# A change to a kernel

A Trainium2 kernel in Tile. Each change is traced through the code before it is run; then its result is given, and at the end why.

## The inputs

From the reference program:

~~~python
kernel_name = 'mk_hybrid_d1_jaxref_r8_bd9ab5'
~~~

The reference program's inputs, by name, type and shape:

~~~text
L0_attn_a_x: float32 [4, 1024, 256]
L0_attn_a_lora_start_indices: int32 [4]
L0_attn_a_Wq: float32 [256, 256]
L0_attn_a_Aq: float32 [4, 16, 256]
L0_attn_a_Bq: float32 [4, 256, 16]
L0_attn_a_Wk: float32 [256, 256]
L0_attn_a_Ak: float32 [4, 16, 256]
L0_attn_a_Bk: float32 [4, 256, 16]
L0_attn_a_Wv: float32 [256, 256]
L0_attn_a_Av: float32 [4, 16, 256]
L0_attn_a_Bv: float32 [4, 256, 16]
L0_attn_a_Wo: float32 [256, 256]
L0_attn_a_Ao: float32 [4, 16, 256]
L0_attn_a_Bo: float32 [4, 256, 16]
L0_attn_b_w_in: float32 [256, 1288]
L0_attn_b_conv_w: float32 [768, 4]
L0_attn_b_conv_b: float32 [768]
L0_attn_b_dt_bias: float32 [8]
L0_attn_b_A_log: float32 [8]
L0_attn_b_D: float32 [8]
L0_attn_b_norm_w: float32 [512]
L0_attn_b_w_out: float32 [512, 256]
L0_ffn_Wr: float32 [256, 4]
L0_ffn_br: float32 [4]
L0_ffn_Wg: float32 [4, 256, 1024]
L0_ffn_Wu: float32 [4, 256, 1024]
L0_ffn_Wd: float32 [4, 1024, 256]
~~~

## The kernel

This version passes the check below. Parts that the changes do not touch are left out, as marked.

~~~python
import math
from contextlib import ExitStack
import numpy as np
import concourse.bass as bass
import concourse.tile as tile
from concourse import mybir
from concourse._compat import with_exitstack
F32 = mybir.dt.float32
I32 = mybir.dt.int32
AF = mybir.ActivationFunctionType
ALU = mybir.AluOpType
AX = mybir.AxisListType
P = 128
NB, SEQ, D = 4, 1024, 256
NBLK = SEQ // P
NH, DK = 16, 16
HG = NH // 4
NLORA, RANK = 4, 16
LR = NLORA * RANK
NE, DFF = 4, 1024
DIN, DST, DCONV, NMH, HD = 512, 128, 4, 8, 64
NCC = (DIN + 2 * DST) // P
# ... lines 23 to 28 stand in the diff
    shape[axis] = n
    return a.to_broadcast(shape)
@with_exitstack
def hybrid_block(ctx: ExitStack, tc: tile.TileContext, t, out: bass.AP):
    nc = tc.nc
    keep = ctx.enter_context(tc.tile_pool(name="keep", bufs=1))
    psum = ctx.enter_context(tc.tile_pool(name="psum", bufs=2, space=bass.MemoryType.PSUM))
    def ps2(name):
# ... lines 37 to 47 stand in the diff
    eps = keep.tile([P, 1], F32, tag="eps", name="eps")
# ... lines 49 to 74 stand in the diff
        nc.scalar.activation(rstd, mv[:, :, 1], AF.Sqrt, bias=eps)
        nc.vector.reciprocal(rstd, rstd)
        for i in range(n):
# ... lines 78 to 90 stand in the diff
        neg_qk, neg_kq, sel = amats[:, 0, :], amats[:, 1, :], amats[:, 2, :]
        rope = pa.tile([P, NBLK, 2, DK], F32, tag="rope", name="rope")
        nc.scalar.dma_start(rope, t["rope"].rearrange("(n p) w e -> p n w e", p=P))
        wqkv = pa.tile([P, 2, HG * 192], F32, tag="wqkv", name="wqkv")
        nc.scalar.dma_start(wqkv, t["w_qkv"].rearrange("(k p) o -> p k o", p=P))
        a_qkv = pa.tile([LR, 3, D], F32, tag="a_qkv", name="a_qkv")
        nc.scalar.dma_start(a_qkv, t["a_qkv"])
        bt_qkv = pa.tile([LR, HG, 3, 64], F32, tag="bt_qkv", name="bt_qkv")
        nc.scalar.dma_start(bt_qkv, t["b_qkv"])
        bt_o = pa.tile([LR, D], F32, tag="bt_o", name="bt_o")
        nc.scalar.dma_start(bt_o, t["b_o"])
        a_o = pa.tile([LR, HG, 4, 32], F32, tag="a_o", name="a_o")
        nc.vector.memset(a_o, 0.0)
        nc.scalar.dma_start(
            a_o.rearrange("q c j e -> q (c j) e")[:, :, 0:DK], t["a_o"].rearrange("q (h e) -> q h e", e=DK)
        )
        wo = pa.tile([P, HG, D], F32, tag="wo", name="wo")
        nc.vector.memset(wo, 0.0)
        for j in range(4):
            nc.scalar.dma_start(
                wo[32 * j : 32 * j + DK, :, :], t["w_o"].rearrange("(c j e) o -> j e c o", c=HG, j=4)[j]
            )
        starts_i = pa.tile([LR, NLORA], I32, tag="starts_i", name="starts_i")
        nc.scalar.dma_start(starts_i, t["starts"].partition_broadcast(LR))
        owner = pa.tile([LR, 1], F32, tag="owner", name="owner")
        nc.scalar.dma_start(owner, t["owner"])
        starts = pa.tile([LR, NLORA], F32, tag="starts", name="starts")
        nc.vector.tensor_copy(starts, starts_i)
        below = pa.tile([LR, NB, NLORA], F32, tag="below", name="below")
        for b in range(NB):
            nc.vector.tensor_single_scalar(below[:, b, :], starts, float(b), op=ALU.is_le)
        ids = pa.tile([LR, NB], F32, tag="ids", name="ids")
        nc.vector.tensor_reduce(ids, below, axis=AX.X, op=ALU.add)
        nc.vector.tensor_scalar(ids, ids, -1.0, 0.0, op0=ALU.add, op1=ALU.max)
        msk = pa.tile([LR, NB], F32, tag="msk", name="msk")
        nc.vector.tensor_scalar(msk, ids, owner[:, 0:1], None, op0=ALU.is_equal)
        qks, vs = [], []
        for i in range(2):
            qk = pa.tile([P, NBLK, 2, 4, 32], F32, tag=f"qk{i}", name=f"qk{i}")
            v = pa.tile([P, NBLK, 4, 32], F32, tag=f"v{i}", name=f"v{i}")
            nc.gpsimd.memset(qk, 0.0)
            nc.gpsimd.memset(v, 0.0)
            nc.vector.memset(qk[:, :, 1, :, DK : DK + 1], 1.0)
            nc.vector.memset(v[:, :, :, DK : DK + 1], 1.0)
            qks.append(qk)
            vs.append(v)
        def merge(b):
            btm = pa.tile([LR, HG, 3, 64], F32, tag="btm", name=f"btm_{b}")
            btmo = pa.tile([LR, D], F32, tag="btmo", name=f"btmo_{b}")
            nc.vector.tensor_scalar_mul(btm, bt_qkv, msk[:, b : b + 1])
            nc.vector.tensor_scalar_mul(btmo, bt_o, msk[:, b : b + 1])
            weff = pa.tile([P, 2, HG * 192], F32, tag="weff", name=f"weff_{b}")
            for k in range(2):
                pm = ps2(f"merge_{b}_{k}")
                for h in range(2):
                    for w in range(3):
                        nc.tensor.matmul(
                            pm[:, h, 0:384].rearrange("p (c w e) -> p c w e", c=2, w=3)[:, :, w, :],
# ... lines 149 to 153 left out
                nc.vector.tensor_tensor(
# ... lines 155 to 157 left out
                    ALU.add,
                )
            weffo = pa.tile([P, HG, D], F32, tag="weffo", name=f"weffo_{b}")
            pm = ps2(f"mergeo_{b}")
            for c in range(HG):
                nc.tensor.matmul(
                    pm[:, c // 2, (c % 2) * D : (c % 2 + 1) * D],
# ... lines 165 to 169 left out
            nc.vector.tensor_tensor(
                weffo.rearrange("p (h c) o -> p h (c o)", h=2), pm, wo.rearrange("p (h c) o -> p h (c o)", h=2), ALU.add
            )
            return weff, weffo
        def transpose_heads(src, which, tag, name):
            dst = pa.tile([P, SEQ], F32, tag=tag, name=f"{tag}_{name}", bufs=2)
            for g in range(2):
                pt = ps1(f"{tag}_{name}_{g}")
                for i in range(4):
                    nc.tensor.transpose(
                        pt[:, i * P : (i + 1) * P],
                        src[:, 4 * g + i, which, :, :].rearrange("p j e -> p (j e)"),
                        ident,
                    )
                evacuate(g, dst[:, g * 512 : (g + 1) * 512], pt)
            return dst
        def project(b, c, xT, weff, qk, v):
            for bp in range(NBLK // 2):
                blks = slice(2 * bp, 2 * bp + 2)
                pp = ps1(f"qkv_{b}_{c}_{bp}").rearrange("p (n o) -> p n o", n=2)
                for i in range(2):
                    tok = slice((2 * bp + i) * P, (2 * bp + i + 1) * P)
                    for k in range(2):
                        nc.tensor.matmul(
                            pp[:, i, 0:192],
                            xT[:, k, tok],
# ... lines 196 to 201 left out
                t1 = pa.tile([P, 2, 8, DK], F32, tag="rope1", name=f"rope1_{b}_{c}_{bp}", bufs=2)
                t2 = pa.tile([P, 2, 8, DK], F32, tag="rope2", name=f"rope2_{b}_{c}_{bp}", bufs=2)
                nc.vector.tensor_tensor(t1, src, bcast(rope[:, blks, 0, :], 2, 8), ALU.mult)
# ... lines 205 to 207 left out
                for w in range(2):
                    nc.vector.tensor_tensor(
                        t2p[:, :, :, :, w], srcp[:, :, :, :, 1 - w], bcast(sinp[:, :, :, w], 2, 8), ALU.mult
                    )
                nc.gpsimd.tensor_tensor(
                    qk[:, blks].rearrange("p n q j e -> p n (q j) e")[:, :, :, 0:DK], t1, t2, ALU.add
                )
        def row_maxima(b, c, qT, kT, qk):
            mx = pa.tile([P, NBLK, 4, 2], F32, tag="mx", name=f"mx_{b}_{c}", bufs=2)
            for qb in range(NBLK):
                keys = (qb + 1) * P
                for pr in range(2):
                    for h in range((keys + 511) // 512):
                        w = min(512, keys - 512 * h)
                        sc = ps2(f"s1_{b}_{c}_{qb}_{pr}_{h}")
                        for jj in range(2):
                            r = 32 * (2 * pr + jj)
                            nc.tensor.matmul(
                                sc[:, jj, 0:w],
                                qT[r : r + DK, qb * P : (qb + 1) * P],
                                kT[r : r + DK, 512 * h : 512 * h + w],
                                start=True,
                                stop=True,
                            )
                        if 512 * h + w == keys:
                            nc.vector.tensor_tensor(
                                sc[:, :, w - P : w], sc[:, :, w - P : w], bcast(neg_qk, 1, 2), ALU.add
                            )
                        nc.vector.tensor_reduce(
                            mx[:, qb, 2 * pr : 2 * pr + 2, h], sc[:, :, 0:w], axis=AX.X, op=ALU.max
                        )
            nc.vector.tensor_single_scalar(qk[:, 0:4, 0, :, DK], mx[:, 0:4, :, 0], -1.0, op=ALU.mult)
            nc.vector.tensor_reduce(qk[:, 4:8, 0, :, DK], mx[:, 4:8, :, :], axis=AX.X, op=ALU.max, negate=True)
        def attend(b, c, qT, kT, v, oT):
            for qt in range(2):
                acc = ps1(f"acc_{b}_{c}_{qt}")
                nkc = 4 * (qt + 1)
                for kc in range(nkc):
                    off = max(0, kc * P - qt * 512)
                    for pr in range(2):
                        sc = ps2(f"s2_{b}_{c}_{qt}_{kc}_{pr}")
                        for jj in range(2):
                            r = 32 * (2 * pr + jj)
                            nc.tensor.matmul(
                                sc[:, jj, off:512],
                                kT[r : r + DK + 1, kc * P : (kc + 1) * P],
                                qT[r : r + DK + 1, qt * 512 + off : (qt + 1) * 512],
                                start=True,
                                stop=True,
                            )
                        if kc >= 4 * qt:
                            diag = sc[:, :, off : off + P]
                            nc.vector.tensor_tensor(diag, diag, bcast(neg_kq, 1, 2), ALU.add)
                        pe = pa.tile([P, 2, 512], F32, tag="pe", name=f"pe_{b}_{c}_{qt}_{kc}_{pr}", bufs=3)
                        nc.scalar.activation(pe[:, :, off:512], sc[:, :, off:512], AF.Exp, scale=1.0 / math.sqrt(DK))
                        for jj in range(2):
                            j = 2 * pr + jj
                            nc.tensor.matmul(
                                acc[32 * j : 32 * j + 32, off:512],
                                v[:, kc, j, :],
                                pe[:, jj, off:512],
                                start=(kc == 0),
                                stop=(kc == nkc - 1),
                            )
                raw = pa.tile([P, 512], F32, tag="raw", name=f"raw_{b}_{c}_{qt}", bufs=2)
                nc.vector.tensor_copy(raw, acc)
                den = ps1(f"den_{b}_{c}_{qt}")
                nc.tensor.matmul(den, sel, raw, start=True, stop=True)
                inv = pa.tile([P, 512], F32, tag="inv", name=f"inv_{b}_{c}_{qt}", bufs=2)
# ... lines 277 to 287 stand in the diff
                project(b, c, xT, weff, qk, v)
# ... lines 289 to 318 stand in the diff
    nc.sync.dma_start(w_out, t["w_out"].rearrange("(k p) o -> p k o", p=P))
    norm_w = pb.tile([P, DIN // P], F32, tag="norm_w", name="norm_w")
    conv_w = pb.tile([P, NCC, DCONV], F32, tag="conv_w", name="conv_w")
    conv_b = pb.tile([P, NCC], F32, tag="conv_b", name="conv_b")
    heads = pb.tile([P, 3, NMH], F32, tag="heads", name="heads")
    nc.sync.dma_start(conv_w, t["conv_w"].rearrange("(c p) k -> p c k", p=P))
    with nc.allow_non_contiguous_dma(reason="a few per-channel scalars"):
        nc.sync.dma_start(norm_w, t["norm_w"].rearrange("(k p) -> p k", p=P))
        nc.sync.dma_start(conv_b, t["conv_b"].rearrange("(c p) -> p c", p=P))
    for i, name in enumerate(("dt_bias", "A_log", "D")):
        nc.sync.dma_start(heads[:, i, :], t[name].partition_broadcast(P))
    dt_bias, skip = heads[:, 0, :], heads[:, 2, :]
    neg_a = pb.tile([P, NMH], F32, tag="neg_a", name="neg_a")
    nc.scalar.activation(neg_a, heads[:, 1, :], AF.Exp)
# ... lines 333 to 410 stand in the diff
        q = small([4, NMH], "sp_q", name)
        p = small([4, NMH], "sp_p", name)
        nc.vector.tensor_single_scalar(e, dt, -1.0, op=ALU.mult)
        nc.vector.tensor_tensor(e, e, dt, ALU.min)
        nc.scalar.activation(e, e, AF.Exp)
        nc.vector.tensor_single_scalar(s, e, 2.0, op=ALU.add)
        nc.vector.reciprocal(s, s)
        nc.vector.tensor_tensor(s, e, s, ALU.mult)
        nc.vector.tensor_tensor(q, s, s, ALU.mult)
        nc.vector.tensor_single_scalar(p, q, 1.0 / 15.0, op=ALU.mult)
        for n in (13, 11, 9, 7, 5, 3):
            nc.vector.scalar_tensor_tensor(p, p, 1.0 / n, q, op0=ALU.add, op1=ALU.mult)
        nc.vector.scalar_tensor_tensor(p, p, 1.0, s, op0=ALU.add, op1=ALU.mult)
        nc.vector.tensor_single_scalar(dt, dt, 0.0, op=ALU.max)
# ... lines 425 to 435 stand in the diff
            for k in range(2):
                nc.tensor.matmul(
                    pp, w_in[:, k, DIN + cc * P : DIN + (cc + 1) * P], xT[:, k, :], start=(k == 0), stop=(k == 1)
                )
            raw = pb.tile([P, DCONV - 1 + TB], F32, tag="xbc", name=f"raw_{name}_{cc}", bufs=2)
            nc.gpsimd.tensor_copy(raw[:, 0 : DCONV - 1], carry[:, cc, :])
            nc.scalar.copy(raw[:, DCONV - 1 :], pp)
            if g == 0:
                nc.gpsimd.tensor_copy(carry[:, cc, :], raw[:, TB:])
            acc = work(f"xc_{name}_{cc}")
            nc.vector.tensor_scalar_mul(acc, raw[:, 0:TB], conv_w[:, cc, 0:1])
            for k in range(1, DCONV):
                nc.vector.scalar_tensor_tensor(
                    acc, raw[:, k : k + TB], conv_w[:, cc, k : k + 1], acc, op0=ALU.mult, op1=ALU.add
                )
            nc.scalar.activation(acc, acc, AF.Silu, bias=conv_b[:, cc : cc + 1])
            xc.append(acc)
        zs = []
        dt = small([4, NMH], "dt", name)
        pd = ps1(f"dt_{name}")
        for i in range(4):
            tok = slice(i * P, (i + 1) * P)
            pz = ps1(f"z_{name}_{i}")
            for k in range(2):
                nc.tensor.matmul(pz, xT[:, k, tok], w_in[:, k, 0:DIN], start=(k == 0), stop=(k == 1))
            for k in range(2):
                nc.tensor.matmul(
                    pd[:, i * NMH : (i + 1) * NMH],
                    xT[:, k, tok],
                    w_in[:, k, 2 * DIN + 2 * DST :],
                    start=(k == 0),
                    stop=(k == 1),
                )
            z = work(f"z_{name}_{i}")
            nc.scalar.activation(z, pz, AF.Silu)
            zs.append(z)
        nc.vector.tensor_tensor(
            dt, pd[:, 0 : 4 * NMH].rearrange("p (n h) -> p n h", h=NMH), bcast(dt_bias, 1, 4), ALU.add
        )
        softplus(dt, name)
        a = small([4, NMH], "a", name)
        nc.vector.tensor_tensor(a, dt, bcast(neg_a, 1, 4), ALU.mult)
        pc = ps1(f"cs_{name}")
        af = a.rearrange("p n h -> p (n h)")
        nc.tensor.matmul(pc[:, 0 : 4 * NMH], tri, af, start=True, stop=True)
        nc.tensor.matmul(pc[:, 4 * NMH : 8 * NMH], ones, af, start=True, stop=True)
        cs = small([2, 4, NMH], "cs", name)
        nc.vector.tensor_copy(cs.rearrange("p w n h -> p (w n h)"), pc[:, 0 : 8 * NMH])
        rest = small([4, NMH], "rest", name)
        nc.vector.tensor_tensor(rest, cs[:, 1], cs[:, 0], ALU.subtract)
        nc.scalar.activation(rest, rest, AF.Exp)
        ecs = small([2, 4, NMH], "ecs", name)
        nc.scalar.activation(ecs, cs, AF.Exp)
        sumsq = small([4], "sumsq", name)
        for i in range(4):
            last = g == 1 and i == 3
            tok = slice(i * P, (i + 1) * P)
            n = f"{name}_{i}"
            ms = []
            for q in range(2):
                hd = slice(4 * q, 4 * q + 4)
                au = work(f"au_{n}_{q}").rearrange("p (h l) -> p h l", h=4)
                nc.gpsimd.tensor_tensor(au, bcast(a[:, i, hd], 2, P), bcast(tri, 1, 4), ALU.mult)
                pr = ps1(f"csl_{n}_{q}")
                nc.tensor.matmul(pr, ones, au.rearrange("p h l -> p (h l)"), start=True, stop=True)
                m = work(f"m_{n}_{q}").rearrange("p (h l) -> p h l", h=4)
                nc.vector.tensor_tensor(
                    m, pr.rearrange("p (h l) -> p h l", h=4), bcast(cs[:, 0, i, hd], 2, P), ALU.subtract
                )
                nc.vector.tensor_single_scalar(m, m, 0.0, op=ALU.min)
                nc.scalar.activation(m, m, AF.Exp)
                ms.append(m)
            pg = ps1(f"g_{n}")
            nc.tensor.matmul(pg[:, 0:P], xc[4][:, tok], xc[5][:, tok], start=True, stop=True)
            gm = small([P], "gm", n)
            nc.vector.tensor_tensor(gm, pg[:, 0:P], tri, ALU.mult)
            for m in ms:
                nc.gpsimd.tensor_tensor(m, m, bcast(gm, 1, 4), ALU.mult)
            px = ps1(f"xh_{n}")
            for cc in range(4):
                nc.tensor.transpose(px[:, cc * P : (cc + 1) * P], xc[cc][:, tok], ident)
            xh = work(f"xh_{n}")
            nc.scalar.copy(xh, px)
            def per_head(w):
                return w.rearrange("p (h e) -> p h e", h=NMH)
            xdt = work(f"xdt_{n}")
            nc.vector.tensor_tensor(per_head(xdt), per_head(px), bcast(dt[:, i, :], 2, HD), ALU.mult)
            nc.gpsimd.tensor_tensor(per_head(xh), per_head(xh), bcast(skip, 2, HD), ALU.mult)
            py = ps1(f"y_{n}")
            for h in range(NMH):
                nc.tensor.matmul(
                    py[:, h * HD : (h + 1) * HD],
                    ms[h // 4][:, h % 4, :],
                    xdt[:, h * HD : (h + 1) * HD],
                    start=True,
                    stop=True,
                )
            y = work(f"yb_{n}")
            nc.vector.tensor_tensor(y, py, xh, ALU.add)
            if state is not None:
                po = ps1(f"yo_{n}")
                nc.tensor.matmul(po, xc[5][:, tok], state, start=True, stop=True)
                off = work(f"yoff_{n}")
                nc.vector.tensor_tensor(per_head(off), per_head(po), bcast(ecs[:, 0, i, :], 2, HD), ALU.mult)
                nc.gpsimd.tensor_tensor(y, y, off, ALU.add)
            nc.vector.tensor_tensor(zs[i], y, zs[i], ALU.mult)
            nc.scalar.activation(y, zs[i], AF.Square, accum_out=sumsq[:, i : i + 1])
            if not last:
                pbt = ps1(f"b_{n}")
                nc.tensor.transpose(pbt[:, 0:P], xc[4][:, tok], ident)
                bt = small([P], "bt", n)
                nc.scalar.copy(bt, pbt[:, 0:P])
# ... lines 548 to 560 stand in the diff
        for i in range(4):
            pt = ps1(f"yT_{name}_{i}")
            for k in range(4):
                nc.tensor.transpose(pt[:, k * P : (k + 1) * P], zs[i][:, k * P : (k + 1) * P], ident)
            yT = work(f"yT_{name}_{i}")
            evacuate(i, yT, pt)
            po = ps1(f"mo_{name}_{i}")
# ... lines 568 to 582 stand in the diff
    tri = (p[:, None] <= p[None, :]).astype(np.float32)
    neg = np.where(p[None, :] > p[:, None], np.float32(MASKED), np.float32(0.0))
    sel = (p[:, None] == 32 * (p[None, :] // 32) + DK).astype(np.float32)
    inv_freq = np.float32(10000.0) ** (-np.arange(0, DK, 2, dtype=np.float32) / np.float32(DK))
    ang = (np.arange(SEQ, dtype=np.float32)[:, None] * inv_freq[None, :]).astype(np.float64)
    cos, sin = np.cos(ang), np.sin(ang)
    rope = np.stack([np.stack([cos, cos], -1), np.stack([-sin, sin], -1)], 1).reshape(SEQ, 2, DK)
    return {
        "mats": np.stack([ident, tri]),
        "amats": np.stack([neg, neg.T, sel]).astype(np.float32),
        "rope": rope.astype(np.float32),
        "owner": (np.arange(LR) // RANK).astype(np.float32)[:, None],
    }
def kernel(**inputs):
    import concourse.bacc as bacc
    from concourse.bass_utils import run_bass_kernel_spmd as run
    got = {k: np.asarray(v) for k, v in inputs.items()}
    at, mb, ff = "L0_attn_a_", "L0_attn_b_", "L0_ffn_"
    arrays = {
        "x": got[at + "x"],
        "starts": got[at + "lora_start_indices"],
        "w_qkv": np.stack([got[at + "W" + n] for n in "qkv"])
        .reshape(3, HG, 64, D)
        .transpose(3, 1, 0, 2)
        .reshape(D, HG * 192),
        "a_qkv": np.stack([got[at + "A" + n] for n in "qkv"]).reshape(3, LR, D).transpose(1, 0, 2),
        "b_qkv": np.stack([got[at + "B" + n] for n in "qkv"])
        .reshape(3, NLORA, HG, 64, RANK)
        .transpose(1, 4, 2, 0, 3)
        .reshape(LR, HG, 3, 64),
        "w_o": got[at + "Wo"].T,
        "a_o": got[at + "Ao"].reshape(LR, D),
        "b_o": got[at + "Bo"].transpose(0, 2, 1).reshape(LR, D),
    }
    for n in ("w_in", "conv_w", "conv_b", "dt_bias", "A_log", "D", "norm_w", "w_out"):
        arrays[n] = got[mb + n]
    for n in ("Wr", "br", "Wg", "Wu", "Wd"):
        arrays[n] = got[ff + n]
    arrays.update(_constants())
    arrays = {f"in_{k}": np.ascontiguousarray(v) for k, v in arrays.items()}
    nc = bacc.Bacc("TRN2", target_bir_lowering=False, num_devices=1)
    t = {
        k[3:]: nc.dram_tensor(k, v.shape, mybir.dt.from_np(v.dtype), kind="ExternalInput").ap()
        for k, v in arrays.items()
    }
    out = nc.dram_tensor("out_y", (NB, SEQ, D), F32, kind="ExternalOutput").ap()
    with tile.TileContext(nc) as tc:
        hybrid_block(tc, t, out)
    r = run(nc, [arrays], core_ids=[0])
    return r.results[0]["out_y"]
~~~

## The check

Each version is built for the chip and then run in the instruction-level simulator with its race detector on. The run must end, and the outputs must be finite and agree with the reference within bounds. A version can fail by a data race, a semaphore race, a deadlock, NaN or inf, wrong values, a read of memory that it has not written, or a refusal by the build. The simulator fills memory that was never written with NaN and refuses most reads of bytes that still belong to an earlier tile. Tile gives a tile its slot at its first write; tiles of one tag take their slots in the order in which the code first writes them, while other ready work may be reordered; a deadlock over slots is found when the kernel is built.

## Change 1, to the kernel above

~~~diff
--- before.py
+++ after.py
@@ -23,6 +23,11 @@
 EPS = 1e-5
 MASKED = -1e30
 TB = 512
+NTOK = NB * SEQ
+W_ROW = 2 * D + 2
+FT = 256
+NT = NTOK // FT + NE - 1
+OOB = 1 << 24
 def bcast(ap, axis, n):
     a = ap.unsqueeze(axis)
     shape = list(a.shape)
@@ -37,11 +42,8 @@
         return psum.tile([P, 2, 512], F32, tag="two", name=name, bufs=2)
     def ps1(name):
         return psum.tile([P, 512], F32, tag="one", name=name, bufs=4)
-    x_sb = keep.tile([P, NB * NBLK, D], F32, tag="x", name="x_sb")
     mats = keep.tile([P, 2, P], F32, tag="mats", name="mats")
     nc.sync.dma_start(mats, t["mats"].rearrange("m p c -> p m c"))
-    for b in range(NB):
-        nc.sync.dma_start(x_sb[:, b * NBLK : (b + 1) * NBLK, :], t["x"][b].rearrange("(n p) d -> p n d", p=P))
     ident, tri = mats[:, 0, :], mats[:, 1, :]
     ones = keep.tile([P, P], F32, tag="ones", name="ones")
     nc.vector.memset(ones, 1.0)
@@ -49,26 +51,34 @@
     nc.vector.memset(eps, EPS)
     wr = keep.tile([P, 2, NE], F32, tag="wr", name="wr")
     br = keep.tile([P, NE], F32, tag="br", name="br")
-    rank = keep.tile([P, NE], F32, tag="rank", name="rank")
-    for e in range(NE):
-        nc.vector.memset(rank[:, e : e + 1], float(NE - e))
-    wgu = {}
-    def load_wgu(pool, e):
-        for name in ("Wg", "Wu"):
-            w = pool.tile([P, 2, DFF], F32, tag=f"{name}{e}", name=f"{name}{e}")
-            nc.gpsimd.dma_start(w, t[name][e].rearrange("(k p) f -> p k f", p=P))
-            wgu[name, e] = w
+    nc.gpsimd.dma_start(wr, t["Wr"].rearrange("(k p) e -> p k e", p=P))
+    nc.gpsimd.dma_start(br, t["br"].partition_broadcast(P))
+    def counted(shape, pattern, name, base=0, by_partition=0):
+        i = keep.tile([P, *shape], I32, tag=f"{name}_i", name=f"{name}_i")
+        nc.gpsimd.iota(i, pattern=pattern, base=base, channel_multiplier=by_partition)
+        f = keep.tile([P, *shape], F32, tag=name, name=name)
+        nc.vector.tensor_copy(f, i)
+        return f
+    rank = counted([NE], [[-1, NE]], "rank", base=NE)
+    region = counted([NE], [[NTOK, NE]], "region", base=-1)
+    which = counted([NE], [[1, NE]], "which")
+    tile_no = counted([NT], [[1, NT]], "tile_no")
+    in_tile = counted([NT, FT // P], [[0, NT], [P, FT // P]], "in_tile", by_partition=1)
+    token_no = keep.tile([P, NTOK // P], I32, tag="token_no", name="token_no")
+    nc.gpsimd.iota(token_no, pattern=[[P, NTOK // P]], base=0, channel_multiplier=1)
+    goes_on = keep.tile([P, NE, 4], F32, tag="goes_on", name="goes_on")
+    nc.vector.memset(goes_on, 1.0)
+    nc.vector.memset(goes_on[:, :, 0:1], 0.0)
     def evacuate(n, dst, src):
         if n % 2:
             nc.scalar.copy(dst, src)
         else:
             nc.vector.tensor_copy(dst, src)
-    def layernorm(pool, xs, name):
+    def layernorm(pool, xs, xln, name):
         n = xs.shape[1]
         stats = pool.tile([P, n, 6], F32, tag="ln_stats", name=f"stats_{name}", bufs=2)
         mv = pool.tile([P, n, 2], F32, tag="ln_mv", name=f"mv_{name}", bufs=2)
         rstd = pool.tile([P, n], F32, tag="ln_rstd", name=f"rstd_{name}", bufs=2)
-        xln = pool.tile([P, n, D], F32, tag="xln", name=f"xln_{name}", bufs=1)
         for i in range(n):
             nc.vector.bn_stats(stats[:, i, :], xs[:, i, :])
             nc.vector.bn_aggr(mv[:, i, :], stats[:, i, :])
@@ -78,13 +88,193 @@
             nc.vector.tensor_scalar(
                 xln[:, i, :], xs[:, i, :], mv[:, i, 0:1], rstd[:, i : i + 1], op0=ALU.subtract, op1=ALU.mult
             )
-        return xln
     def transposed(xln, dst, name):
         for k in range(2):
             pt = ps1(f"xT_{name}_{k}")
             for i in range(4):
                 nc.tensor.transpose(pt[:, i * P : (i + 1) * P], xln[:, i, k * P : (k + 1) * P], ident)
             evacuate(k, dst[:, k, :], pt)
+    sorted_rows = tc.dram_tile([NE * NTOK, W_ROW], F32, name="sorted_rows")
+    x_mid = tc.dram_tile([NTOK, D], F32, name="x_mid")
+    def small(shape, tag, name, dtype=F32, bufs=2):
+        return keep.tile([P, *shape], dtype, tag=tag, name=f"{tag}_{name}", bufs=bufs)
+    def new_rows(name):
+        return small([4, W_ROW], "rows", name)
+    counts = {"now": None}
+    def reset_counts(name):
+        counts["now"] = small([NE], "count", name)
+        nc.vector.memset(counts["now"], 0.0)
+    def send(rows, tok0, name):
+        xln = rows[:, :, 0:D]
+        layernorm(keep, rows[:, :, D : 2 * D], xln, f"f{name}")
+        xT = small([2, TB], "xT_r", name, bufs=1)
+        transposed(xln, xT, f"f{name}")
+        pl = ps1(f"route_{name}")
+        for i in range(4):
+            for k in range(2):
+                nc.tensor.matmul(
+                    pl[:, i * NE : (i + 1) * NE], xT[:, k, i * P : (i + 1) * P], wr[:, k, :], start=(k == 0), stop=(k == 1)
+                )
+        lg = small([4, NE], "logits", name)
+        chosen = small([4, NE], "chosen", name)
+        top = small([4], "top", name)
+        nc.vector.tensor_tensor(lg, pl[:, 0 : 4 * NE].rearrange("p (n e) -> p n e", e=NE), bcast(br, 1, 4), ALU.add)
+        nc.vector.tensor_reduce(top, lg, axis=AX.X, op=ALU.max)
+        nc.vector.tensor_tensor(lg, lg, bcast(top, 2, NE), ALU.subtract)
+        nc.vector.tensor_single_scalar(chosen, lg, 0.0, op=ALU.is_ge)
+        nc.scalar.activation(lg, lg, AF.Exp)
+        nc.vector.tensor_tensor(chosen, chosen, bcast(rank, 1, 4), ALU.mult)
+        nc.vector.tensor_reduce(top, chosen, axis=AX.X, op=ALU.max)
+        nc.vector.tensor_tensor(chosen, chosen, bcast(top, 2, NE), ALU.is_equal)
+        total = small([4], "total", name)
+        nc.vector.tensor_reduce(total, lg, axis=AX.X, op=ALU.add)
+        nc.vector.reciprocal(rows[:, :, 2 * D], total)
+        nc.vector.tensor_copy(rows[:, :, 2 * D + 1].bitcast(I32), token_no[:, tok0 // P : tok0 // P + 4])
+        pc = ps1(f"rank_{name}")
+        flat = chosen.rearrange("p n e -> p (n e)")
+        nc.tensor.matmul(pc[:, 0 : 4 * NE], tri, flat, start=True, stop=True)
+        nc.tensor.matmul(pc[:, 4 * NE : 8 * NE], ones, flat, start=True, stop=True)
+        within = pc[:, 0 : 4 * NE].rearrange("p (n e) -> p n e", e=NE)
+        blocks = pc[:, 4 * NE : 8 * NE].rearrange("p (n e) -> p e n", e=NE)
+        before, now = counts["now"], small([NE], "count", name)
+        run = small([NE, 4], "run", name)
+        per = small([NE, 4], "per", name)
+        nc.vector.tensor_copy(per, blocks)
+        nc.vector.tensor_tensor_scan(
+            run.rearrange("p e n -> p (e n)"),
+            goes_on.rearrange("p e n -> p (e n)"),
+            per.rearrange("p e n -> p (e n)"),
+            0.0,
+            op0=ALU.mult,
+            op1=ALU.add,
+        )
+        nc.vector.tensor_tensor(now, before, run[:, :, 3], ALU.add)
+        counts["now"] = now
+        nc.vector.tensor_tensor(run, run, per, ALU.subtract)
+        place = small([4, NE], "place", name)
+        nc.vector.tensor_tensor(place, within, run.rearrange("p e n -> p n e"), ALU.add)
+        offset = small([NE], "offset", name)
+        nc.vector.tensor_tensor(offset, before, region, ALU.add)
+        nc.vector.tensor_tensor(place, place, bcast(offset, 1, 4), ALU.add)
+        nc.vector.tensor_tensor(place, place, chosen, ALU.mult)
+        slot = small([4], "slot", name)
+        nc.vector.tensor_reduce(slot, place, axis=AX.X, op=ALU.add)
+        slot_i = small([4], "slot_i", name, I32)
+        nc.vector.tensor_copy(slot_i, slot)
+        for i in range(4):
+            nc.gpsimd.indirect_dma_start(
+                out=sorted_rows,
+                out_offset=bass.IndirectOffsetOnAxis(ap=slot_i[:, i : i + 1], axis=0),
+                in_=rows[:, i, :],
+                in_offset=None,
+            )
+    def tile_table(name):
+        cnt = counts["now"]
+        n_i = small([NE], "n_i", name, I32)
+        n_t = small([NE], "n_t", name)
+        nc.vector.tensor_single_scalar(n_t, cnt, float(FT - 1), op=ALU.add)
+        nc.vector.tensor_copy(n_i, n_t)
+        nc.vector.tensor_single_scalar(n_i, n_i, FT.bit_length() - 1, op=ALU.logical_shift_right)
+        nc.vector.tensor_copy(n_t, n_i)
+        end = small([NE], "end", name)
+        nc.vector.tensor_tensor_scan(end, ones[:, 0:NE], n_t, 0.0, op0=ALU.mult, op1=ALU.add)
+        first = small([NE], "first", name)
+        nc.vector.tensor_tensor(first, end, n_t, ALU.subtract)
+        def table(tag):
+            return small([NT, NE], tag, name)
+        tiles = bcast(tile_no, 2, NE)
+        is_in, j, part = table("is_in"), table("j"), table("part")
+        nc.vector.tensor_tensor(is_in, tiles, bcast(end, 1, NT), ALU.is_lt)
+        nc.vector.tensor_tensor(j, tiles, bcast(first, 1, NT), ALU.subtract)
+        nc.vector.tensor_single_scalar(part, j, 0.0, op=ALU.is_ge)
+        nc.vector.tensor_tensor(is_in, is_in, part, ALU.mult)
+        nc.vector.tensor_single_scalar(j, j, float(FT), op=ALU.mult)
+        def summed(value, tag):
+            r = small([NT], tag, name)
+            nc.vector.tensor_tensor(part, value, is_in, ALU.mult)
+            nc.vector.tensor_reduce(r, part, axis=AX.X, op=ALU.add)
+            return r
+        expert = summed(bcast(which, 1, NT), "expert")
+        left = table("left")
+        nc.vector.tensor_tensor(left, bcast(cnt, 1, NT), j, ALU.subtract)
+        limit = summed(left, "limit")
+        nc.vector.tensor_tensor(left, j, bcast(region, 1, NT), ALU.add)
+        nc.vector.tensor_single_scalar(left, left, 1.0, op=ALU.add)
+        row = summed(left, "row")
+        steer = small([2, NT], "steer", name, I32)
+        nc.vector.tensor_copy(steer[:, 0, :], expert)
+        nc.vector.tensor_copy(steer[:, 1, :], row)
+        over = small([NT, FT // P], "over", name)
+        nc.vector.tensor_tensor(over, in_tile, bcast(limit, 2, FT // P), ALU.is_ge)
+        nc.vector.tensor_single_scalar(over, over, float(OOB), op=ALU.mult)
+        over_i = small([NT, FT // P], "over_i", name, I32)
+        nc.vector.tensor_copy(over_i, over)
+        return steer, over_i
+    def ffn_tile(pf, n, steer, over, dst, name):
+        def mine(shape, tag, name, dtype=F32, bufs=2):
+            return pf.tile([P, *shape], dtype, tag=tag, name=f"{tag}_{name}", bufs=bufs)
+        e = nc.sync.value_load(steer[0:1, 0, n : n + 1], min_val=0, max_val=NE - 1)
+        row = nc.sync.value_load(steer[0:1, 1, n : n + 1], min_val=0, max_val=NE * NTOK - FT)
+        rows = mine([FT // P, W_ROW], "t_rows", name)
+        nc.sync.dma_start(rows, sorted_rows[bass.ds(row, FT), :].rearrange("(i p) w -> p i w", p=P))
+        w = {}
+        for which in ("Wg", "Wu"):
+            w[which] = mine([2, DFF], f"t_{which}", name)
+            nc.sync.dma_start(
+                w[which], t[which].rearrange("e d f -> (e d) f")[bass.ds(e * D, D), :].rearrange("(k p) f -> p k f", p=P)
+            )
+        wd = mine([DFF // P, D], "t_Wd", name)
+        nc.sync.dma_start(
+            wd, t["Wd"].rearrange("e f d -> (e f) d")[bass.ds(e * DFF, DFF), :].rearrange("(f p) d -> p f d", p=P)
+        )
+        pt = ps1(f"xT_{name}").rearrange("p (k i c) -> p k i c", k=2, i=2)
+        for i in range(FT // P):
+            for k in range(2):
+                nc.tensor.transpose(pt[:, k, i, :], rows[:, i, k * P : (k + 1) * P], ident)
+        xT = mine([2, FT], "t_xT", name)
+        nc.vector.tensor_copy(xT.rearrange("p k (i c) -> p k i c", i=2), pt)
+        hs = []
+        for q in range(DFF // P // 2):
+            gu = ps2(f"gu_{name}_{q}").rearrange("p f (w c) -> p f w c", w=2)
+            for i in range(2):
+                f = 2 * q + i
+                for j, which in enumerate(("Wg", "Wu")):
+                    for k in range(2):
+                        nc.tensor.matmul(
+                            gu[:, i, j, :], w[which][:, k, f * P : (f + 1) * P], xT[:, k, :], start=(k == 0), stop=(k == 1)
+                        )
+            h = mine([2, FT], "t_h", f"{name}_{q}", bufs=8)
+            nc.scalar.activation(h, gu[:, :, 0, :], AF.Silu)
+            nc.vector.tensor_tensor(h, gu[:, :, 1, :], h, ALU.mult)
+            hs.append(h)
+        y = ps1(f"y_{name}").rearrange("p (i o) -> p i o", i=2)
+        xo = mine([FT // P, D], "t_out", name)
+        to = mine([FT // P], "t_to", name, I32)
+        nc.vector.tensor_tensor(to, rows[:, :, 2 * D + 1].bitcast(I32), over[:, n, :], ALU.bitwise_or)
+        for i in range(FT // P):
+            for f in range(DFF // P):
+                nc.tensor.matmul(
+                    y[:, i, :],
+                    hs[f // 2][:, f % 2, i * P : (i + 1) * P],
+                    wd[:, f, :],
+                    start=(f == 0),
+                    stop=(f == DFF // P - 1),
+                )
+            nc.vector.scalar_tensor_tensor(
+                xo[:, i, :], y[:, i, :], rows[:, i, 2 * D : 2 * D + 1], rows[:, i, D : 2 * D], op0=ALU.mult, op1=ALU.add
+            )
+            nc.gpsimd.indirect_dma_start(
+                out=dst,
+                out_offset=bass.IndirectOffsetOnAxis(ap=to[:, i : i + 1], axis=0),
+                in_=xo[:, i, :],
+                in_offset=None,
+                bounds_check=NTOK - 1,
+                oob_is_err=False,
+            )
+    def ffn(pf, dst, name):
+        steer, over = tile_table(name)
+        for n in range(NT):
+            ffn_tile(pf, n, steer, over, dst, f"{name}_{n}")
     def attention(pa):
         amats = pa.tile([P, 3, P], F32, tag="amats", name="amats")
         nc.scalar.dma_start(amats, t["amats"].rearrange("m p c -> p m c"))
@@ -277,11 +467,15 @@
                 nc.vector.reciprocal(inv, den)
                 nc.gpsimd.tensor_tensor(oT[:, c, qt * 512 : (qt + 1) * 512], raw, inv, ALU.mult)
         for b in range(NB):
+            x_sb = pa.tile([P, NBLK, D], F32, tag="x", name=f"x_{b}", bufs=2)
+            nc.sync.dma_start(x_sb, t["x"][b].rearrange("(n p) d -> p n d", p=P))
             weff, weffo = merge(b)
             xT = pa.tile([P, 2, SEQ], F32, tag="xT", name=f"xT_{b}")
             for g in range(2):
-                xs = x_sb[:, b * NBLK + 4 * g : b * NBLK + 4 * g + 4, :]
-                transposed(layernorm(pa, xs, f"a{b}_{g}"), xT[:, :, g * 512 : (g + 1) * 512], f"a{b}_{g}")
+                xs = x_sb[:, 4 * g : 4 * g + 4, :]
+                xln = pa.tile([P, 4, D], F32, tag="xln", name=f"xln_a{b}_{g}")
+                layernorm(pa, xs, xln, f"a{b}_{g}")
+                transposed(xln, xT[:, :, g * 512 : (g + 1) * 512], f"a{b}_{g}")
             oT = pa.tile([P, HG, SEQ], F32, tag="oT", name=f"oT_{b}")
             for c in range(HG):
                 qk, v = qks[c % 2], vs[c % 2]
@@ -289,30 +483,26 @@
                 kT = transpose_heads(qk, 1, "kT", f"{b}_{c}")
                 row_maxima(b, c, transpose_heads(qk, 0, "qT", f"{b}_{c}_0"), kT, qk)
                 attend(b, c, transpose_heads(qk, 0, "qT", f"{b}_{c}_1"), kT, v, oT)
-            for bp in range(NBLK // 2):
-                po = ps1(f"po_{b}_{bp}").rearrange("p (n o) -> p n o", n=2)
-                for i in range(2):
-                    tok = slice((2 * bp + i) * P, (2 * bp + i + 1) * P)
-                    for c in range(HG):
-                        nc.tensor.matmul(po[:, i, :], oT[:, c, tok], weffo[:, c, :], start=(c == 0), stop=(c == HG - 1))
-                xs = x_sb[:, b * NBLK + 2 * bp : b * NBLK + 2 * bp + 2, :]
-                nc.vector.tensor_tensor(xs, po, xs, ALU.add)
+            for g in range(2):
+                rows = new_rows(f"a{b}_{g}")
+                for bp in range(2):
+                    po = ps1(f"po_{b}_{g}_{bp}").rearrange("p (n o) -> p n o", n=2)
+                    for i in range(2):
+                        tok = slice((4 * g + 2 * bp + i) * P, (4 * g + 2 * bp + i + 1) * P)
+                        for c in range(HG):
+                            nc.tensor.matmul(
+                                po[:, i, :], oT[:, c, tok], weffo[:, c, :], start=(c == 0), stop=(c == HG - 1)
+                            )
+                    xs = x_sb[:, 4 * g + 2 * bp : 4 * g + 2 * bp + 2, :]
+                    nc.vector.tensor_tensor(rows[:, 2 * bp : 2 * bp + 2, D : 2 * D], po, xs, ALU.add)
+                send(rows, b * SEQ + g * TB, f"a{b}_{g}")
+    reset_counts("f1")
     with tc.tile_pool(name="attn", bufs=1) as pa:
-        for e in range(2):
-            load_wgu(keep, e)
-        nc.gpsimd.dma_start(wr, t["Wr"].rearrange("(k p) e -> p k e", p=P))
-        nc.gpsimd.dma_start(br, t["br"].partition_broadcast(P))
         attention(pa)
+    pf = ctx.enter_context(tc.tile_pool(name="ffn", bufs=1))
     pb = ctx.enter_context(tc.tile_pool(name="phase_b", bufs=1))
     def work(name):
-        return pb.tile([P, 512], F32, tag="work", name=name, bufs=18)
-    wd = []
-    for e in range(NE):
-        if e >= 2:
-            load_wgu(pb, e)
-        w = pb.tile([P, DFF // P, D], F32, tag=f"Wd{e}", name=f"Wd{e}")
-        nc.gpsimd.dma_start(w, t["Wd"][e].rearrange("(f p) d -> p f d", p=P))
-        wd.append(w)
+        return pb.tile([P, 512], F32, tag="work", name=name, bufs=19)
     w_in = pb.tile([P, 2, 2 * DIN + 2 * DST + NMH], F32, tag="w_in", name="w_in")
     nc.sync.dma_start(w_in, t["w_in"].rearrange("(k p) o -> p k o", p=P))
     w_out = pb.tile([P, DIN // P, D], F32, tag="w_out", name="w_out")
@@ -333,78 +523,6 @@
     nc.vector.tensor_single_scalar(neg_a, neg_a, -1.0, op=ALU.mult)
     for k in range(DIN // P):
         nc.vector.tensor_scalar_mul(w_out[:, k, :], w_out[:, k, :], norm_w[:, k : k + 1])
-    carry = pb.tile([P, NCC, DCONV - 1], F32, tag="carry", name="carry")
-    def small(shape, tag, name):
-        return pb.tile([P, *shape], F32, tag=tag, name=f"{tag}_{name}", bufs=2)
-    def normed(xs, name):
-        xln = layernorm(pb, xs, name)
-        xT = pb.tile([P, 2, TB], F32, tag="xT_b", name=f"xT_{name}", bufs=2)
-        transposed(xln, xT, name)
-        return xln, xT
-    def ffn_route(xs, name):
-        _, xT = normed(xs, name)
-        pl = ps1(f"route_{name}")
-        for i in range(4):
-            for k in range(2):
-                nc.tensor.matmul(
-                    pl[:, i * NE : (i + 1) * NE], xT[:, k, i * P : (i + 1) * P], wr[:, k, :], start=(k == 0), stop=(k == 1)
-                )
-        pr = small([4, NE], "probs", name)
-        gate = small([4, NE], "gate", name)
-        top = small([4], "top", name)
-        first = small([4], "first", name)
-        nc.vector.tensor_tensor(pr, pl[:, 0 : 4 * NE].rearrange("p (n e) -> p n e", e=NE), bcast(br, 1, 4), ALU.add)
-        nc.vector.tensor_reduce(top, pr, axis=AX.X, op=ALU.max)
-        nc.vector.tensor_tensor(pr, pr, bcast(top, 2, NE), ALU.subtract)
-        nc.scalar.activation(pr, pr, AF.Exp)
-        nc.vector.tensor_reduce(top, pr, axis=AX.X, op=ALU.add)
-        nc.vector.reciprocal(top, top)
-        nc.vector.tensor_tensor(pr, pr, bcast(top, 2, NE), ALU.mult)
-        nc.vector.tensor_reduce(top, pr, axis=AX.X, op=ALU.max)
-        nc.vector.tensor_tensor(gate, pr, bcast(top, 2, NE), ALU.is_equal)
-        nc.vector.tensor_tensor(gate, gate, bcast(rank, 1, 4), ALU.mult)
-        nc.vector.tensor_reduce(first, gate, axis=AX.X, op=ALU.max)
-        nc.vector.tensor_tensor(gate, gate, bcast(first, 2, NE), ALU.is_equal)
-        nc.vector.tensor_tensor(gate, gate, bcast(top, 2, NE), ALU.mult)
-        return xT, gate
-    def ffn_expert(e, xs, xT, gate, name):
-        hs = []
-        for f in range(DFF // P):
-            gu = ps2(f"gu_{name}_{f}")
-            for w, which in enumerate(("Wg", "Wu")):
-                for k in range(2):
-                    nc.tensor.matmul(
-                        gu[:, w, :], wgu[which, e][:, k, f * P : (f + 1) * P], xT[:, k, :], start=(k == 0), stop=(k == 1)
-                    )
-            h = work(f"h_{name}_{f}")
-            nc.scalar.activation(h, gu[:, 0, :], AF.Silu)
-            nc.vector.tensor_tensor(h, gu[:, 1, :], h, ALU.mult)
-            hs.append(h)
-        for tp in range(2):
-            y = ps1(f"y_{name}_{tp}").rearrange("p (n o) -> p n o", n=2)
-            for i in range(2):
-                blk = 2 * tp + i
-                for f, h in enumerate(hs):
-                    nc.tensor.matmul(
-                        y[:, i, :], h[:, blk * P : (blk + 1) * P], wd[e][:, f, :], start=(f == 0), stop=(f == len(hs) - 1)
-                    )
-            for i in range(2):
-                blk = 2 * tp + i
-                nc.vector.scalar_tensor_tensor(
-                    xs[:, blk, :], y[:, i, :], gate[:, blk, e : e + 1], xs[:, blk, :], op0=ALU.mult, op1=ALU.add
-                )
-    def ffn(b, which):
-        tiles = [x_sb[:, b * NBLK + 4 * g : b * NBLK + 4 * g + 4, :] for g in range(2)]
-        routed = [ffn_route(tiles[0], f"f{which}_{b}_0")]
-        for g in range(2):
-            for e in range(NE):
-                ffn_expert(e, tiles[g], *routed[g], f"{which}_{b}_{g}_{e}")
-                if g == 0 and e == 1:
-                    routed.append(ffn_route(tiles[1], f"f{which}_{b}_1"))
-            if which == 2:
-                nc.sync.dma_start(
-                    out[b, g * TB : (g + 1) * TB, :].rearrange("(n p) d -> p n d", p=P), tiles[g]
-                )
     def softplus(dt, name):
         e = small([4, NMH], "sp_e", name)
         s = small([4, NMH], "sp_s", name)
@@ -425,11 +543,19 @@
         nc.vector.scalar_tensor_tensor(dt, p, 2.0, dt, op0=ALU.mult, op1=ALU.add)
     def mamba_half(b, g, state):
         name = f"m{b}_{g}"
-        xs = x_sb[:, b * NBLK + 4 * g : b * NBLK + 4 * g + 4, :]
-        xln, xT = normed(xs, name)
+        tok0 = b * SEQ + g * TB
+        xs = pb.tile([P, 4, D], F32, tag="xs", name=f"xs_{name}", bufs=2)
+        nc.sync.dma_start(xs, x_mid[tok0 : tok0 + TB, :].rearrange("(n p) d -> p n d", p=P))
+        xln = pb.tile([P, 4, D], F32, tag="xln", name=f"xln_{name}", bufs=2)
+        layernorm(pb, xs, xln, name)
+        xT = pb.tile([P, 2, TB], F32, tag="xT_b", name=f"xT_{name}", bufs=2)
+        transposed(xln, xT, name)
         nc.gpsimd.tensor_tensor(xs, xs, xln, ALU.add)
         if g == 0:
+            carry = pb.tile([P, NCC, DCONV - 1], F32, tag="carry", name=f"carry_{b}", bufs=NB)
             nc.gpsimd.memset(carry, 0.0)
+            carries[b] = carry
+        carry = carries[b]
         xc = []
         for cc in range(NCC):
             pp = ps1(f"xbc_{name}_{cc}")
@@ -548,13 +674,14 @@
                 nc.gpsimd.tensor_tensor(per_head(xdt), per_head(xdt), bcast(rest[:, i, :], 2, HD), ALU.mult)
                 pst = ps1(f"st_{n}")
                 nc.tensor.matmul(pst, bt, xdt, start=True, stop=True)
-                new = pb.tile([P, DIN], F32, tag="state", name=f"state_{n}", bufs=2)
+                new = pb.tile([P, DIN], F32, tag="state", name=f"state_{n}", bufs=NB + 2)
                 if state is None:
                     nc.vector.tensor_copy(new, pst)
                 else:
                     nc.gpsimd.tensor_tensor(per_head(new), per_head(state), bcast(ecs[:, 1, i, :], 2, HD), ALU.mult)
                     nc.vector.tensor_tensor(new, pst, new, ALU.add)
                 state = new
+        rows = new_rows(name)
         rstd = small([4], "m_rstd", name)
         nc.scalar.activation(rstd, sumsq, AF.Sqrt, bias=eps, scale=1.0 / DIN)
         nc.vector.reciprocal(rstd, rstd)
@@ -568,15 +695,17 @@
             for k in range(4):
                 nc.tensor.matmul(po[:, 0:D], yT[:, k * P : (k + 1) * P], w_out[:, k, :], start=(k == 0), stop=(k == 3))
             nc.vector.scalar_tensor_tensor(
-                xs[:, i, :], po[:, 0:D], rstd[:, i : i + 1], xs[:, i, :], op0=ALU.mult, op1=ALU.add
+                rows[:, i, D : 2 * D], po[:, 0:D], rstd[:, i : i + 1], xs[:, i, :], op0=ALU.mult, op1=ALU.add
             )
+        send(rows, tok0, name)
         return state
-    for b in range(NB):
-        ffn(b, 1)
-        state = None
-        for g in range(2):
-            state = mamba_half(b, g, state)
-        ffn(b, 2)
+    ffn(pf, x_mid, "f1")
+    reset_counts("f2")
+    carries, states = [None] * NB, [None] * NB
+    for g in range(2):
+        for b in range(NB):
+            states[b] = mamba_half(b, g, states[b])
+    ffn(pf, out.rearrange("b s d -> (b s) d"), "f2")
 def _constants():
     p = np.arange(P)
     ident = np.eye(P, dtype=np.float32)
~~~

### Trace

1. Hunks in order.
- Constants: NTOK=4096, W_ROW=514, FT=256, NT=19, OOB=2^24.
- Resident `x_sb`, Wg/Wu/Wd and the old router are removed. Counting tables are added in `keep`.
- `layernorm` takes its destination.
- DRAM tiles `sorted_rows` [16384,514] and `x_mid` [4096,256] are added, with `send`, `tile_table`, `ffn_tile` and `ffn`.
- Attention loads `x` per batch and writes `rows`.
- The `ffn` pool is added, and `work` goes to 19 buffers.
- Mamba reads `x_mid`, `carry` is held per batch, and `state` has NB+2=6 buffers.
- The driver runs f1, all mamba halves, then f2.

2. Does phase B still fit?
- `keep`: constants and counters about 2332; rows 2*8224=16448; layernorm 288; xT_r 4096; routing scalars about 960; tile tables about 3800; mamba smalls about 4928. Total about 32852 bytes.
- `ffn`: t_rows 8224; Wg, Wu and Wd 49152; xT 4096; h 16384; out 4096; to 16. Total 81968.
- `phase_b`: w_in 10304; w_out 4096; small weights 264; work 38912; carry 288; xs and xln 16384; layernorm 288; xT_b 8192; xbc 4120; state 12288. Total 95136.
- The sum is 209956 against about 208 KiB. Rounding small slots to 32 bytes adds roughly 1 KiB, which still fits. Attention loses 32 KiB of resident x plus 32 KiB of weights and gains far less.

3. Are the destination slots right? `tri` is one for p <= c, so `within` is an inclusive rank, 1 for the first chosen token. `region` is 4096e-1. For expert 2, first token, nothing before: 1+0+0+8191 = 8192, the base of region 2. The scan over `goes_on` resets at n=0, and subtracting `per` makes it exclusive. `now = before + run[:, :, 3]` carries the count through 8 sends. Slots are unique within each scatter.

4. Is the router complete? After subtracting the maximum, the chosen logit is 0, so its probability is 1/total, stored in column 512. Ties go to the largest rank, 4-e, as before. `wr` and `br` are loaded early. The int32 token number goes into column 513 by an int32 copy. Values stay below 4096, exact even through fp32.

5. Does the tile table cover every count? `(cnt+255)>>8` is a ceiling. The four ceilings sum to at most 16+3=19=NT. The row is 4096e+256j, at most 16128 = `NE * NTOK - FT`, inside the loader's bound. For n beyond the last tile, `is_in` is all zero, so expert=0, row=0 and limit=0. Every row then gets OOB ORed in, and 2^24 exceeds `NTOK - 1`, so its write is skipped.

6. Can slots deadlock? `state` at g=0, b=3 holds three finals plus state and new, 5 of 6. At g=1, b=0 it holds four finals plus one new, also 5. Slots come from a free pool, so finals staying live do not block the others. `carry` has four buffers for four batches. `count` needs before and now, 2 of 2; the first `now` after f2's reset waits for f1's table reads, which depend on nothing later. `rows` has two buffers, released after four scatters. `h` uses 4 per tile out of 8.

7. Are PSUM groups kept apart? In `gu`, each f occupies one bank, with Wg in columns 0-255 and Wu in 256-511. The Wu start clears the bank's bits after Wg's group has closed, and data stays, as the Trainium skill on PSUM states. `y` closes i=0 before i=1 starts. `pc` uses two closed single matmuls. The maximum matmul width remains 512.

8. Is DRAM traffic ordered? The scatters name all of `sorted_rows`; the reads name a dynamic slice of the same tile, so a dependency is recorded. `x_mid` is likewise scattered and then read under its own name. f2 scatters overwrite `sorted_rows` after f1's reads by the same tracking. The Trainium skill on DMA says only the full completion semaphore orders such a pair, and the generated waits are of that kind.

9. Who writes every byte that f1 reads? The only writers of `sorted_rows` are the scatters in `send`, one row per token, 4096 of 16384 rows. `ffn_tile` reads `sorted_rows[bass.ds(row, FT), :]`, always 256 full rows. With a count of 1000 for expert 0, its tiles start at 0, 256, 512 and 768; the last reads rows 768..1023, while only 768..999 exist. Rows 1000..1023 have no writer. It is avoided only if every expert count is a multiple of 256 (and expert 0 fills its first tile for the surplus tiles). Drawn inputs almost surely give a remainder.

10. Does `over` close this? It is used only in `to`, after the load, and suppresses the final scatter. The load, `nc.tensor.transpose(pt[:, k, i, :], rows[:, i, ...], ident)`, the expert matmuls, Silu and the scaled add all consume the tail. No memset precedes the load. Each gate/up matmul keeps tokens in separate columns and the down matmul in separate partitions, so the tail would stay in its own rows there. The transpose contracts over token partitions against `ident`; evaluated as the stated `in.T @ identity`, NaN*0 would even reach the 104 good tokens of that block. In either case never-written bytes are read and are NaN.

11. Other new operands: `to` ORs raw int32 bits on VectorE, legal in bit mode, and `value_load` reads steer from partition 0, written by copies before. The scatters are issued from GpSimd, as indirect DMA requires. These places yield no fault.

12. Weighing: space, counts, slots and ordering close by arithmetic. The unwritten tail of the expert regions is met on every schedule, at the first partial tile of f1. The expected first failure is the load of rows that no scatter wrote, with NaN on the way as its other face. The remaining doubt is whether masked tail values are tolerated when their final writes are dropped.

Verdict before the run: it reads memory that it has not written, or goes out of bounds (chance of passing: 32 in 100).

### Result

The version produced NaN or inf.

~~~text
NonfiniteError: sorted_rows_98 has 2570 nan elements, 1.953125%
~~~

## Trying a fix

Step 9 found it: 2570 NaN elements are 5 rows of `W_ROW` 514, and 1.953125% is 5 of the 256 rows in one `sorted_rows` load. Finite contents are needed under every tail before the load; clearing all 16384 rows once, before the first scatter, suits any count.

~~~diff
--- before.py
+++ after.py
@@ -101,4 +101,8 @@
     def new_rows(name):
         return small([4, W_ROW], "rows", name)
+    blank = new_rows("blank")
+    nc.vector.memset(blank, 0.0)
+    for n in range(NE * NTOK // TB):
+        nc.sync.dma_start(sorted_rows[n * TB : (n + 1) * TB, :].rearrange("(i p) w -> p i w", p=P), blank)
     counts = {"now": None}
     def reset_counts(name):
~~~

The 32 stores of 512 rows cover all 16384 rows, and the scatters, which name the whole tensor, must wait for them. In f2 a tail holds zeros or finite rows from f1, and `over` still drops its output. `blank` borrows a slot of tag `rows`, so no space is added, and its release depends on nothing later. What remains is a fault that the NaN hid, in the indirect writes, `x_mid` or the routing values. Chance of passing: 85 in 100.

The patched version passed the check.

The run confirms that 32 stores from `blank` make every load of `sorted_rows` finite; it does not show how a tail behaves on a chip, where the patched version was not run. The patch cures the fault and keeps the whole change. It adds 32 stores, and the first scatter waits until all 16384 rows are cleared, though only the rows that are loaded without having been scattered need it. Blank rows scattered to the tails once counts are known would be another place.

## Why change 1 failed

The deciding rule is the check's NaN fill of memory never written; the gap itself comes from the code, since `tile_table` rounds each expert's count up to whole tiles. Before the change no such gap existed: `ffn_expert` ran every expert over all tokens of a tile that was resident in full, and `gate` zeroed the experts not chosen.

On a chip the outcome is unclear (not run). Tail results are meant to be dropped. But stale bytes would pass through the transpose, which the Trainium skill on TensorE gives as `in.T @ identity`, where a NaN could reach good tokens. A stale sign bit would also make the index negative, and how the bounds check treats a negative index is left open here.

The trace in hindsight. Step 9 decided it, with "always 256 full rows" against one scattered row per token. Step 12 led with the refused read and gave NaN as its other face; the message shows the NaN.

Step 2 has two wrong figures and one overstated comparison. "routing scalars about 960" is 832; "tile tables about 3800" is 3928. The two errors cancel, so 32852, and the sum 209956, stand. "gains far less" overstates it for attention: it gains 31248 in `keep` plus 16384 for `x`, 47632 bytes against 65536 lost; the conclusion that it fits stands.

The closing doubt, whether masked tail values are tolerated, is settled for the check, which objects to them. Whether NaN spreads through the transpose stays open. In f2 the tails of the patched version hold zeros or rows left from f1, both finite. No step rested on left-out lines.

To carry over. When a change packs rows by a data-dependent count and reads them back in fixed tiles, compare the rows written with the rows each tile loads, and check that the padding is initialised before the load; a mask on the final store does not cover the read.
